# A change to a kernel

A Trainium2 kernel in raw Bass. Each change is traced through the code before it is run; then its result is given, and at the end why.

## The inputs

From the reference program:

~~~python
kernel_name = 'mk_xattn_ffn_d1_seqx_r4_43d380'
~~~

The reference program's inputs, by name, type and shape:

~~~text
x: float32 [4, 512, 512]
ctx_512: float32 [4, 512, 128]
L0_xattn_W_k: float32 [128, 128]
L0_xattn_b_k: float32 [128]
L0_xattn_ln_gamma: float32 [512]
L0_xattn_ln_beta: float32 [512]
L0_ffn_Wg: float32 [8, 512, 512]
L0_ffn_Wu: float32 [8, 512, 512]
L0_ffn_Wd: float32 [8, 512, 512]
L0_ffn_Ga: float32 [2, 512, 64]
L0_ffn_Gb: float32 [2, 64, 512]
L0_ffn_Ua: float32 [2, 512, 64]
L0_ffn_Ub: float32 [2, 64, 512]
L0_ffn_Da: float32 [2, 512, 64]
L0_ffn_Db: float32 [2, 64, 512]
L0_ffn_Wr: float32 [512, 8]
L0_ffn_temperature: float32 [1]
~~~

## The kernel

This version passes the check below. Parts that the changes do not touch are left out, as marked.

~~~python
import math
from contextlib import ExitStack
import concourse.bass as bass
from concourse import mybir
B, S, D = 4, 512, 512
C = 128
E, F, R = 8, 512, 64
P = 128
KT = D // P
FT = F // P
TT = S // P
NBLK = B
LORA_EXPERTS = 2
POSITIONS = E
# ... lines 15 to 17 left out
EARLIER = FT
UNIT_CREDIT = 2
# ... lines 20 to 29 left out
OUT_BANK = [0, 1]
SIM_BANK = [2, 3, 0, 1]
STEPS = 2 * (POSITIONS - 1)
SWAP = POSITIONS - 1
GATE, UP = 0, 1
BANK_B, BANK_C = 1, 2
COMBO = {1: 2, 2: 3, 3: 7, 4: 1, 5: 4, 6: 5, 7: 6}
C12, C11, C22, C21 = 0, 1, 2, 3
DOWN_ORDER = (0, 2, 1, 3)
LORA_JOBS = ((0, 2), (0, 0), (0, 1), (1, 2), (1, 0), (1, 1))
HALF = S // 2
FIRST, SECOND, WHOLE = slice(0, HALF), slice(HALF, S), slice(0, S)
def xattn_ffn_kernel(nc, x, xT, ctxT, wkT, bk, gamma, beta, wg, wu, wd, loraT, lora, wr, temperature, out):
# ... lines 43 to 47 left out
    with ExitStack() as ctx:
        def sb(name, shape, dt=fp32):
            return ctx.enter_context(nc.sbuf_tensor(name, shape, dt))
        def sem(name):
            return ctx.enter_context(nc.semaphore(name))
# ... lines 53 to 55 left out
        def at(name, kb, shape, dt=fp32):
            return nc.alloc_sbuf_tensor_at(name, shape, dt, offset=arena_at + int(kb * KB))
        xacc = at("xacc", 0, [P, B * TT * D])
        xT_hi = at("xT_hi", 32, [P, B * KT * S], f32r)
        xT_lo = at("xT_lo", 64, [P, B * KT * S], f32r)
# ... lines 61 to 67 left out
        mid = at("mid", 188, [P, 2, S])
        zt = at("zt", 192, [P, TT, S])
        lora_a, lora_b, lora_w = (at(name, kb, shape) for name, kb, shape in
# ... lines 71 to 77 stand in the diff
        t3_sum = at("t3_sum", 64 + 8, [P, 2 * S])
        piece = [at(f"piece{i}", kb, [P, 8, 2 * P]) for i, kb in enumerate((48, 120, 56))]
        piece_lo = [at(f"piece_lo{i}", kb, [P, 8, 2 * P], f32r) for i, kb in enumerate((48, 120, 56))]
# ... lines 81 to 84 left out
        mids = [at(f"mids{h}", kb, [P, FT, S]) for h, kb in enumerate((176, 152))]
        mids_lo = [at(f"mids_lo{h}", kb, [P, FT, S], f32r) for h, kb in enumerate((176, 152))]
        mids_hi = [at(f"mids_hi{h}", kb, [P, FT, S], f32r) for h, kb in enumerate((168, 144))]
        gates = [at(f"gates{m}", kb, [P, 4, S]) for m, kb in enumerate((192, 184))]
        p5_sb = sb("p5_sb", [P, S])
        u2_sb = at("u2_sb", 80, [P, 2, 2048])[:, :, 1792:2048]
# ... lines 91 to 97 stand in the diff
        wr_sb = sb("wr_sb", [P, KT, E])
        temp_sb = sb("temp_sb", [P, 1])
        inv_temp = sb("inv_temp", [P, 1])
# ... lines 101 to 103 left out
        fold = sb("fold", [2 * E, E])
# ... lines 105 to 125 left out
        def in_raw(first, n):
            return w_raw[:, :, :, :].rearrange("p m k c -> p (m k c)")[:, first * 512:(first + n) * 512]
        x_cols = in_raw(0, 4).rearrange("p (k i) -> p k i", k=4)
        kv = in_raw(4, 1).rearrange("p (j d) -> p j d", j=4)
# ... lines 130 to 136 stand in the diff
        ident = in_raw(10, 1)[:, 2 * C:2 * C + P]
        gamma_sb = in_raw(11, 1)
        tiles = ctx.enter_context(nc.psum_tensor("tiles", [P, 4, 512], fp32))
        gate_up = ctx.enter_context(nc.psum_tensor("gate_up", [P, 4, 512], fp32))
# ... lines 141 to 158 left out
        lora_hi = sem("lora_hi")
        lora_a_split_done = sem("lora_a_split_done")
        lora_b_split_done = sem("lora_b_split_done")
# ... lines 162 to 178 left out
        sim_mm = sem("sim_mm")
# ... lines 180 to 184 left out
        x2_ready = sem("x2_ready")
        xT_hi_ready = sem("xT_hi_ready")
        xT_lo_ready = sem("xT_lo_ready")
        logitsT_mm = sem("logitsT_mm")
        logitsT_read = sem("logitsT_read")
        logits_mm = sem("logits_mm")
# ... lines 191 to 197 left out
        hi_made = sem("hi_made")
        lo_made = sem("lo_made")
# ... lines 200 to 212 stand in the diff
        piece_summed = sem("piece_summed")
        piece_hi_made = sem("piece_hi_made")
# ... lines 215 to 218 left out
        p_mm = [None] + [sem(f"p{i}_mm") for i in range(1, 8)]
# ... lines 220 to 225 left out
        mids_hi_made = sem("mids_hi_made")
        mids_lo_made = sem("mids_lo_made")
        d_mm = sem("d_mm")
        d_added = sem("d_added")
        merged_stored = sem("merged_stored")
        def reach(eng, s, count):
            if not isinstance(count, int) or count > 0:
                eng.wait_ge(s, count)
        def tile_of(a, t):
# ... lines 235 to 240 stand in the diff
            return xT[:, a * KT * S:(a + 1) * KT * S].rearrange("p (k i) -> p k i", k=KT)
        def expert_of(k):
            s = 1 + k % SWAP
# ... lines 244 to 247 left out
        def x_operand(i, kt):
            cols = slice(kt * S, (kt + 1) * S)
            if i in (4, 5, 6):
                return tx_hi[:, i - 4, cols], tx_lo[:, i - 4, cols]
            first = {1: 0, 2: 2, 7: KT, 3: KT + 2}[i] + kt
            cols = slice(first * S, (first + 1) * S)
# ... lines 254 to 260 left out
        def _(sp):
# ... lines 262 to 270 left out
            def load_next_piece(j):
                if j < 4 * STEPS:
                    sp.wait_ge(p_mm[4], j - 2)
                    load_piece(j)
            def load_wd(k):
                sp.dma_start(wd_raw[:, :, :], weights_of(k, 2).rearrange("(k p) f -> p k f", p=P)).then_inc(wd_loaded, 16)
            def load_lora(job):
                e, m = LORA_JOBS[job]
                for rows in (slice(0, R), slice(R, 2 * R)):
                    sp.dma_start(lora_a[rows, :], loraT[m, e, :, :]).then_inc(lora_loaded, 16)
                    sp.dma_start(lora_b[rows, :], lora[m, e, :, :]).then_inc(lora_loaded, 16)
                sp.dma_start(lora_w[:, :, :], (wg, wu, wd)[m][e, :, :].rearrange("(k p) f -> p k f", p=P)).then_inc(lora_loaded, 16)
            def store_merged(job):
                e, m = LORA_JOBS[job]
                sp.wait_ge(lora_added, 2 * job + 2)
                sp.dma_start(merged[e, m, :, :].rearrange("(k p) f -> p k f", p=P), lora_w[:, :, :]).then_inc(merged_stored, 16)
# ... lines 287 to 313 left out
            for a in range(2, B):
                sp.wait_ge(kv_mm, 2 * a)
# ... lines 316 to 361 stand in the diff
        @block.gpsimd
        def _(pool):
# ... lines 364 to 366 left out
            nc.gpsimd.memset(fold[:, :], 0.0).then_inc(consts_made, 1)
# ... lines 368 to 370 left out
            nc.gpsimd.affine_select(out=below[:, :, :], in_=below[:, :, :], compare_op=ALU.is_gt, fill=0.0,
                                    base=0, pattern=[[1, E], [-1, E]], channel_multiplier=0).then_inc(masks_made, 1)
            for i in range(2):
                nc.gpsimd.affine_select(out=fold[:, :], in_=fold[:, :], compare_op=ALU.not_equal, fill=1.0,
                                        base=-i * E, pattern=[[-1, E]], channel_multiplier=1).then_inc(masks_made, 1)
# ... lines 376 to 386 left out
            def low_part(n, f, tokens=WHOLE):
                pool.wait_ge(hi_made, n * FT + f + 1 + EARLIER)
                if tokens == WHOLE:
                    pool.wait_ge(down_mm, n * TT + BLOCK_CREDIT)
                nc.gpsimd.tensor_tensor(mid_lo[:, f, tokens], mid[:, f % 2, tokens], plain(mid_hi[:, f, tokens]),
                                        ALU.subtract).then_inc(lo_made, 1)
            def first_gate_up_low_parts(pieces):
                for f in pieces:
                    cols = slice(f * P, (f + 1) * P)
                    pool.wait_ge(w_hi_made, f + 1)
                    for m in range(2):
                        ins = nc.gpsimd.tensor_tensor(w_lo[:, m, :, cols], first_raw(m)[:, :, cols],
                                                      plain(w_hi[:, m, :, cols]), ALU.subtract)
                    ins.then_inc(w_gu_ready, 1)
            def first_down_low_part(k):
                pool.wait_ge(w_hi_made, 5)
# ... lines 403 to 425 stand in the diff
            half_inverse_root(0, 2)
            first_gate_up_low_parts((1, 2, 3))
            for f in range(FT):
# ... lines 429 to 432 left out
            def first_expert(n, tokens=WHOLE):
# ... lines 434 to 436 left out
                low_part(n, 2, tokens)
                inverse_root(n + 1, 2)
                low_part(n, 3, tokens)
# ... lines 440 to 467 stand in the diff
            act.dma_start(bk_col[:, :], bk.rearrange("(d o) -> d o", o=1)).then_inc(bk_loaded, 16)
            act.wait_ge(consts_made, 4)
            nc.scalar.activation(half_less_center[:, :], neg_half[:, 0:1], ACT.Copy, scale=2 * GOLDEN_CENTER - 1)\
              .then_inc(center_made, 1)
            def split_gate_up(g, f, src):
                cols = slice(f * P, (f + 1) * P)
                for m in range(2):
                    ins = nc.scalar.activation(w_hi[:, m, :, cols], src(m)[:, :, cols], ACT.Copy)
                ins.then_inc(w_hi_made, 1)
            def split_down(src):
                nc.scalar.activation(w_hi[:, 2, :, :], src(2), ACT.Copy).then_inc(w_hi_made, 1)
            def raw(m):
                return w_raw[:, m, :, :]
            def unit(n, f, tokens=WHOLE):
# ... lines 482 to 527 left out
            def lora_high_parts(q):
                act.wait_ge(lora_loaded, 80 * q + 80)
                nc.scalar.activation(lora_a_split[:, :], lora_a[:, :], ACT.Copy).then_inc(lora_hi, 1)
                nc.scalar.activation(lora_b_hi[:, :], lora_b[:, :], ACT.Copy).then_inc(lora_hi, 1)
# ... lines 532 to 577 left out
            first_expert(B - 2, False)
            unit(B - 1, 0)
# ... lines 580 to 586 stand in the diff
                if j < 4 * STEPS:
                    act.wait_ge(piece_summed, 4 * j + 4)
                    nc.scalar.activation(piece_hi[j % 3][:, :, :], piece[j % 3][:, 1:8, :], ACT.Copy)\
                       .then_inc(piece_hi_made, 1)
            def wd_high_part(k):
                act.wait_ge(wd_loaded, 16 * k + 16)
                nc.scalar.activation(wd_hi[:, :, :], wd_raw[:, :, :], ACT.Copy).then_inc(wd_hi_made, 1)
            def copy_p1(j):
                act.wait_ge(p_mm[1], j + 1)
                reach(act, c_made[C11], j)
                nc.scalar.activation(s1_sb[:, :], gate_bank(j), ACT.Copy).then_inc(s1_made, 1)
            def copy_p5(j):
                act.wait_ge(p_mm[5], j + 1)
                reach(act, c_made[C22], j)
                nc.scalar.activation(p5_sb[:, :], gate_up[:, BANK_B, :], ACT.Copy).then_inc(p5_made, 1)
            def copy_u2(j):
                act.wait_ge(p_mm[6], j + 1)
                reach(act, c_made[C12], j)
                nc.scalar.activation(u2_sb, rows_of(gate_bank(j)), ACT.Copy).then_inc(u2_made, 1)
            def gate_silu(k, m, c):
                j = 4 * k + m
                if c == C21:
                    act.wait_ge(p_mm[4], j + 1)
                    nc.scalar.activation(gates[m][:, c, :], gate_bank(j), ACT.Silu).then_inc(gates_made, 1)
                else:
                    act.wait_ge(c_made[c], j + 1)
                    nc.scalar.activation(gates[m][:, c, :], gates[m][:, c, :], ACT.Silu).then_inc(gates_made, 1)
            def mid_high_part(k, m, c):
# ... lines 615 to 701 stand in the diff
        def _(dve):
            dve.sem_inc(mid_made, UNIT_CREDIT)
# ... lines 704 to 780 left out
            def add_attention(a, ts=range(TT)):
                for t in ts:
# ... lines 783 to 785 left out
                    nc.vector.scalar_tensor_tensor(tile_of(a, t), zt[:, t, :], rsum[:, t:t + 1], tile_of(a, t),
                                                   ALU.mult, ALU.add).then_inc(x2_ready, 1)
            def ln2_stats(a):
                dve.wait_ge(x2_ready, a * TT + TT)
                set_eps(2, 0, LN_EPS)
                for t in range(TT):
                    nc.vector.bn_stats(bn[:, t, :], tile_of(a, t)).then_inc(bn_done[2], 1)
# ... lines 793 to 799 stand in the diff
                nc.vector.tensor_scalar(z[:, :, :], banks[:, 3, 0:TT * E].rearrange("p (t e) -> p t e", t=TT),
                                        1.0, None, ALU.mult).then_inc(logits_read, 1)
            def router(a):
                count = [0]
                def step(ins):
                    ins.then_inc(router_dve, 1)
                    count[0] += 1
                    dve.wait_ge(router_dve, a * ROUTER_STEPS + count[0])
# ... lines 808 to 837 left out
            def unit(n, f, tokens=WHOLE):
                u = n * FT + f + EARLIER
                dve.wait_ge(silu_made, u + 1)
                dve.wait_ge(lo_made, u - 1 + UNIT_CREDIT)
                nc.vector.tensor_tensor(mid[:, f % 2, tokens], silu[:, f % 2, tokens], gate_up[:, 2 * (f % 2) + 1, tokens],
                                        ALU.mult).then_inc(mid_made, 1)
# ... lines 844 to 862 left out
            def lora_a_low_part(job):
                dve.wait_ge(lora_hi, 2 * job + 2)
                nc.vector.tensor_tensor(lora_a_split[R:2 * R, :], lora_a[R:2 * R, :], plain(lora_a_split[R:2 * R, :]),
                                        ALU.subtract).then_inc(lora_a_split_done, 1)
            def add_lora(job):
                dve.wait_ge(lora_mm, job + 1)
                for h in range(2):
                    part = lora_w[:, 2 * h:2 * h + 2, :]
                    nc.vector.tensor_tensor(part, part, tiles[:, 2 * h:2 * h + 2, :], ALU.add).then_inc(lora_added, 1)
# ... lines 872 to 883 left out
            def piece_low_part(j):
                if j >= 4 * STEPS:
                    return
                dve.wait_ge(piece_hi_made, j + 1)
                for first, last in ((1, 5), (5, 8)):
                    ins = nc.vector.tensor_tensor(piece_lo[j % 3][:, first:last, :], piece[j % 3][:, first:last, :],
                                                  plain(piece_hi[j % 3][:, first - 1:last - 1, :]), ALU.subtract)
                ins.then_inc(piece_ready, 1)
            def wd_low_part(k):
                dve.wait_ge(wd_hi_made, k + 1)
                for h in range(2):
                    part = slice(2 * h, 2 * h + 2)
                    ins = nc.vector.tensor_tensor(wd_lo[:, part, :], wd_raw[:, part, :], plain(wd_hi[:, part, :]),
                                                  ALU.subtract)
                ins.then_inc(wd_ready, 1)
# ... lines 899 to 919 left out
            def make_mid(k, m, c):
# ... lines 921 to 923 left out
                if c == C21:
                    dve.wait_ge(p_mm[4], j + 1)
                    nc.vector.tensor_tensor(target, gates[m][:, c, :], gate_bank(j), ALU.mult).then_inc(mids_made, 1)
                else:
                    dve.wait_ge(c_made[c], j + 1)
                    nc.vector.tensor_tensor(target, gates[m][:, c, :], target, ALU.mult).then_inc(mids_made, 1)
            def add_down(k, h):
                b, s = 2 * (k // SWAP) + h, 1 + k % SWAP
                for t in range(TT):
                    dve.wait_ge(d_mm, 8 * k + 4 * h + t + 1)
                    nc.vector.scalar_tensor_tensor(tile_of(b, t), tiles[:, t, :],
                                                   rw[:, (b * TT + t) * E + s:(b * TT + t) * E + s + 1], tile_of(b, t),
# ... lines 936 to 949 stand in the diff
              .then_inc(ctx_centered_made, 1)
            dve.wait_ge(kv_mm, 1)
            nc.vector.tensor_scalar(kv, gate_up[:, 2, :].rearrange("p (j d) -> p j d", j=4), 1.0 / S, None, ALU.mult)\
# ... lines 953 to 955 left out
            nc.vector.reciprocal(inv_temp[:, :], temp_sb[:, :]).then_inc(inv_temp_made, 1)
# ... lines 957 to 1021 left out
                accumulate(n, n, 0)
# ... lines 1023 to 1141 stand in the diff
            def three_passes(dst, w_h, w_l, x_h, x_l, first, last):
                nc.tensor.matmul(dst, w_h, x_h, start=first, stop=False)
                nc.tensor.matmul(dst, w_h, x_l, start=False, stop=False)
                return nc.tensor.matmul(dst, w_l, x_h, start=False, stop=last)
            def project_kv(a):
                pe.wait_ge(ctx_centered_made, a + 1)
                for j in range(4):
                    ins = nc.tensor.matmul(gate_up[:, 2, j * C:(j + 1) * C], ctx_centered[:, j * P:(j + 1) * P], wkT_sb,
                                           start=True, stop=True)
                ins.then_inc(kv_mm, 1)
            def project_kvT(a):
                nc.tensor.matmul(gate_up[:, 3, :], wkT_sb, ctxT_sb, start=True, stop=True).then_inc(kv_mm, 1)
            def transpose_tile(dst, src):
                for k in range(KT):
                    ins = nc.tensor.transpose(dst[:, k * P:(k + 1) * P], src[:, k * P:(k + 1) * P], ident[:, :])
# ... lines 1157 to 1164 left out
            def scores(a, t):
                pe.wait_ge(kvT_ready, a + 1)
                pe.wait_ge(outT_ready, 2 * a + (1 if t < 2 else 2))
                nc.tensor.matmul(tiles[:, SIM_BANK[t], :], outT[:, t * P:(t + 1) * P], kvT, start=True, stop=True)\
                  .then_inc(sim_mm, 1)
# ... lines 1170 to 1172 left out
            def route(a, banks):
                for k in range(KT):
                    nc.tensor.matmul(banks[0:2 * E, 2, :], wr_split[:, k, :], block_of(xT_hi, a)[:, k, :],
                                     start=(k == 0), stop=False)
                    ins = nc.tensor.matmul(banks[0:2 * E, 2, :], wr_split[:, k, :], block_of(xT_lo, a)[:, k, :],
                                           start=False, stop=(k == KT - 1))
                ins.then_inc(logitsT_mm, 1)
# ... lines 1180 to 1186 stand in the diff
                pe.wait_ge(mid_made, n * FT + f - 1 + EARLIER + UNIT_CREDIT)
                p = f % 2
                cols = slice(f * P, (f + 1) * P)
# ... lines 1190 to 1227 left out
            def product(j, i, dst, first=False, last=False):
                hi, lo = piece_hi[j % 3], piece_lo[j % 3]
                for kt in range(2):
# ... lines 1231 to 1235 left out
                    ins = nc.tensor.matmul(dst, w_h, x_l, start=False, stop=last and kt == 1, skip_group_check=True)
                ins.then_inc(p_mm[i], 1)
            def fourth(j):
                pe.wait_ge(c_made[C22], j + 1)
                product(j, 4, gate_bank(j), last=True)
            def quad(j, pending):
# ... lines 1242 to 1245 left out
                if j >= 2:
                    before = j - 2
                    if before % 4 < 2:
                        pe.wait_ge(gates_made, 8 * (before // 4) + 4 * (before % 4) + 4)
# ... lines 1250 to 1262 stand in the diff
                pe.wait_ge(s1_made, j + 1)
# ... lines 1264 to 1289 stand in the diff
                if r == 0:
                    pe.wait_ge(acc_done, B * TT + BLOCK_CREDIT)
                if h == 0 and k < len(LORA_JOBS):
                    pe.wait_ge(lora_added, 2 * k + 2)
                for i, f in enumerate(DOWN_ORDER):
                    pe.wait_ge(mids_lo_made, 8 * k + 2 * i + 2 - h)
                    for t in range(TT):
# ... lines 1297 to 1299 left out
                        ins = three_passes(tiles[:, t, :], mids_hi[h][:, f, toks], mids_lo[h][:, f, toks],
# ... lines 1301 to 1431 left out
~~~

## The check

Each version is built for the chip and then run in the instruction-level simulator with its race detector on. The run must end, and the outputs must be finite and agree with the reference within bounds. A version can fail by a data race, a semaphore race, a deadlock, NaN or inf, wrong values, a read of memory that it has not written, or a refusal by the build. The simulator fills memory that was never written with NaN and refuses most reads of bytes that still belong to an earlier tile.

## Change 1, to the kernel above

~~~diff
--- before.py
+++ after.py
@@ -71,7 +71,9 @@
                                   (("lora_a", 16, [P, S]), ("lora_b", 20, [P, S]), ("lora_w", 24, [P, 4, S])))
         lora_a_split, lora_b_hi, lora_b_lo = (at(name, kb, [P, S], f32r) for name, kb in
                                               (("lora_a_split", 18), ("lora_b_hi", 22), ("lora_b_lo", 20)))
-        x_sums = at("x_sums", 16, [P, 4, 2 * S])
+        x_back = at("x_back", 16, [P, 4, 2 * S])
+        xT_hi_again = at("xT_hi_again", 32, [P, B * KT * S])
+        xT_lo_again = at("xT_lo_again", 64, [P, B * KT * S])
         tx_hi = at("tx_hi", 96, [P, 3, 2 * S], f32r)
         tx_lo = at("tx_lo", 108, [P, 3, 2 * S], f32r)
         tx_sum = at("tx_sum", 108, [P, 3, 2 * S])
@@ -91,7 +93,8 @@
         beta_at = nc.sbuf_base + (-nc.sbuf_base) % 32
         beta_sb = sb("beta_sb", [P, S])
         s1_sb = nc.alloc_sbuf_tensor_at("s1_sb", [P, S], fp32, offset=beta_at)
-        x_spill = nc.dram_tensor("x_spill", [2, P, KT * S], fp32, kind="Internal").ap()
+        x_spill = nc.dram_tensor("x_spill", [2, 2, P, KT * S], fp32, kind="Internal").ap()
+        x21_spill = nc.dram_tensor("x21_spill", [P, 2 * S], fp32, kind="Internal").ap()
         acc_spill = nc.dram_tensor("acc_spill", [P, 2 * TT * D], fp32, kind="Internal").ap()
         merged = nc.dram_tensor("merged", [LORA_EXPERTS, 3, 512, 512], fp32, kind="Internal").ap()
         bk_col = sb("bk_col", [P, 1])
@@ -130,7 +133,8 @@
         kvT = in_raw(5, 1)
         ctxT_sb = in_raw(6, 1)
         outT = in_raw(7, 1)
-        logitsT = in_raw(8, 1)[0:2 * E, :]
+        logitsT_early = in_raw(8, 1)[0:2 * E, :]
+        logitsT_last = in_raw(4, 1)[0:2 * E, :]
         ctx_centered = in_raw(9, 1)
         xn = [x_cols[:, t, :] for t in range(TT)]
         wkT_sb = in_raw(10, 1)[:, C:2 * C]
@@ -200,13 +204,14 @@
         down_mm = sem("down_mm")
         acc_done = sem("acc_done")
         stored = sem("stored")
-        x_staged = sem("x_staged")
         x_stored = sem("x_stored")
+        x21_stored = sem("x21_stored")
+        x_back_loaded = sem("x_back_loaded")
+        x_again = {product: sem(f"x_again{product}") for product in (1, 2, 3)}
         sums_made = sem("sums_made")
         t_made = sem("t_made")
         t_hi_made = sem("t_hi_made")
         x_ready = sem("x_ready")
-        x_sums_loaded = sem("x_sums_loaded")
         acc_stored = sem("acc_stored")
         acc_loaded = sem("acc_loaded")
         piece_loaded = [sem(f"piece_loaded{i}") for i in range(3)]
@@ -235,6 +240,8 @@
             return xacc[:, bass.ds((a * TT + t) * D, D)]
         def plain(ap):
             return ap.bitcast(fp32)
+        def logitsT_of(a):
+            return logitsT_last if a == B - 1 else logitsT_early
         def first_raw(m):
             return first_raw_all[:, (1 + m) * KT * S:(2 + m) * KT * S].rearrange("p (k i) -> p k i", k=KT)
         def block_of(xT, a):
@@ -316,46 +323,80 @@
                 load_context(a)
                 sp.wait_ge(transposed, (a - 1) * TT)
                 load_xT(a)
-            sp.wait_ge(x_staged, TT)
-            sp.dma_start(x_spill[0, :, :], zt[:, :, :].rearrange("p t c -> p (t c)")).then_inc(x_stored, 16)
+            def store_x(a):
+                sp.wait_ge(xT_lo_ready, (a + 1) * TT)
+                for part, xT_part in enumerate((xT_hi, xT_lo)):
+                    sp.dma_start(x_spill[a - 2, part, :, :], plain(xT_part[:, a * KT * S:(a + 1) * KT * S])).then_inc(x_stored, 16)
+            def quadrant(b, part, first):
+                return x_spill[b, part, :, first * S:(first + 2) * S]
+            def load_back(slot, source):
+                sp.dma_start(x_back[:, slot, :], source).then_inc(x_back_loaded, 16)
+            def load_again(b, first, product):
+                sp.wait_ge(p_mm[product], 4 * SWAP)
+                cols = slice((b * KT + first) * S, (b * KT + first + 2) * S)
+                for part, xT_part in enumerate((xT_hi_again, xT_lo_again)):
+                    sp.dma_start(xT_part[:, cols], quadrant(b, part, first)).then_inc(x_again[product], 16)
+            store_x(B - 2)
             sp.wait_ge(gu_mm, EARLIER + (B - 1) * FT)
+            sp.wait_ge(x_stored, 32)
             load_piece(0)
-            sp.wait_ge(x_staged, 2 * TT)
-            sp.dma_start(x_spill[1, :, :], zt[:, :, :].rearrange("p t c -> p (t c)")).then_inc(x_stored, 16)
+            store_x(B - 1)
             sp.wait_ge(gu_mm, EARLIER + B * FT)
             load_piece(1)
+            sp.wait_ge(x_stored, 64)
             load_piece(2)
             sp.wait_ge(acc_done, BLOCK_CREDIT + B * TT)
             load_wd(0)
             sp.dma_start(acc_spill, xacc[:, 2 * TT * D:]).then_inc(acc_stored, 16)
+            load_next_piece(3)
             sp.wait_ge(acc_stored, 16)
-            for k in range(STEPS):
+            load_lora(0)
+            load_next_piece(4)
+            load_next_piece(5)
+            store_merged(0)
+            for k in range(1, STEPS):
                 if k < len(LORA_JOBS):
-                    reach(sp, merged_stored, 16 * k)
+                    sp.wait_ge(merged_stored, 16 * k)
                     load_lora(k)
                 if k == SWAP - 1:
                     sp.wait_ge(merged_stored, 16 * len(LORA_JOBS))
-                    sp.wait_ge(x_stored, 32)
-                    for h in range(2):
-                        sp.dma_start(x_sums[:, 2 * h:2 * h + 2, :].rearrange("p g c -> p (g c)"), x_spill[h, :, :])\
-                          .then_inc(x_sums_loaded, 16)
-                if k > 0:
-                    load_next_piece(4 * k + 2)
+                    load_back(0, quadrant(1, 0, 0))
+                    load_back(1, quadrant(1, 1, 0))
+                    load_back(2, quadrant(0, 0, 2))
+                    load_back(3, quadrant(0, 1, 2))
+                load_next_piece(4 * k + 2)
                 if k == SWAP:
                     sp.wait_ge(d_mm, 8 * k)
                     load_wd(k)
                     for i in range(2 * TT):
                         store_out(i, 8 * (k - 1) + i + 1)
-                    sp.wait_ge(x_ready, 11)
+                    sp.wait_ge(x_ready, 8)
                     sp.dma_start(xacc[:, 2 * TT * D:], acc_spill).then_inc(acc_loaded, 16)
                 load_next_piece(4 * k + 3)
+                if k == SWAP - 1:
+                    sp.wait_ge(sums_made, 6)
+                    load_back(1, quadrant(0, 0, 0))
+                    load_back(3, quadrant(0, 1, 0))
+                    sp.dma_start(x21_spill, x_back[:, 2, :]).then_inc(x21_stored, 16)
                 load_next_piece(4 * k + 4)
-                if k not in (0, SWAP):
+                if k == SWAP - 1:
+                    sp.wait_ge(sums_made, 7)
+                    sp.wait_ge(x21_stored, 16)
+                    load_back(3, quadrant(1, 0, 2))
+                    load_back(2, quadrant(1, 1, 2))
+                if k != SWAP:
                     sp.wait_ge(d_mm, 8 * k)
                     load_wd(k)
+                if k == SWAP - 1:
+                    sp.wait_ge(sums_made, 8)
+                    load_back(2, x21_spill)
                 load_next_piece(4 * k + 5)
                 if k < len(LORA_JOBS):
                     store_merged(k)
+                if k == SWAP - 1:
+                    load_again(0, 0, 1)
+                    load_again(1, 2, 3)
+                    load_again(0, 2, 2)
             for i in range(2 * TT):
                 store_out(2 * TT + i, 8 * (STEPS - 1) + i + 1)
             sp.wait_ge(stored, 16 * B * TT)
@@ -403,23 +444,6 @@
                 ins = nc.gpsimd.tensor_tensor(w_lo[:, 2, k, :], first_raw(2)[:, k, :], plain(w_hi[:, 2, k, :]), ALU.subtract)
                 if k == FT - 1:
                     ins.then_inc(w_d_ready, 1)
-            def lora_b_low_part(job):
-                pool.wait_ge(lora_hi, 2 * job + 2)
-                nc.gpsimd.tensor_tensor(lora_b_lo[:, :], lora_b[:, :], plain(lora_b_hi[:, :]), ALU.subtract)\
-                  .then_inc(lora_b_split_done, 1)
-            def stage(a):
-                for k in range(KT):
-                    nc.gpsimd.tensor_tensor(zt[:, k, :], plain(block_of(xT_hi, a)[:, k, :]), plain(block_of(xT_lo, a)[:, k, :]),
-                                            ALU.add).then_inc(x_staged, 1)
-            def x_sum(to, a, first):
-                cols = slice((a * KT + first) * S, (a * KT + first + 2) * S)
-                nc.gpsimd.tensor_tensor(tx_sum[:, to, :], plain(xT_hi[:, cols]), plain(xT_lo[:, cols]), ALU.add)\
-                  .then_inc(sums_made, 1)
-            def mid_low_part(k, m, c):
-                pool.wait_ge(mids_hi_made, 8 * k + 4 * m + c + 1)
-                h, f = 1 if c in (C12, C22) else 0, m if c in (C12, C11) else m + 2
-                nc.gpsimd.tensor_tensor(mids_lo[h][:, f, :], mids[h][:, f, :], plain(mids_hi[h][:, f, :]), ALU.subtract)\
-                  .then_inc(mids_lo_made, 1)
             half_inverse_root(0, 1)
             half_inverse_root(1, 1)
             first_gate_up_low_parts((0,))
@@ -440,28 +464,8 @@
             first_expert(0, SECOND)
             for n in range(1, B - 1):
                 first_expert(n)
-            pool.wait_ge(x2_ready, B * TT)
-            stage(B - 2)
-            pool.wait_ge(xT_lo_ready, B * TT)
-            pool.wait_ge(x_stored, 16)
-            stage(B - 1)
-            low_part(B - 1, 0)
-            low_part(B - 1, 1)
-            pool.wait_ge(transposed, B * TT)
-            pool.wait_ge(logits_mm, B)
-            x_sum(0, 1, 0)
-            x_sum(1, 0, 0)
-            low_part(B - 1, 2)
-            x_sum(2, 1, 2)
-            low_part(B - 1, 3)
-            pool.wait_ge(t_made, 2)
-            x_sum(0, 0, 2)
-            for k in range(STEPS):
-                if k < len(LORA_JOBS):
-                    lora_b_low_part(k)
-                for m in range(2):
-                    for c in (C12, C11, C22, C21):
-                        mid_low_part(k, m, c)
+            for f in range(FT):
+                low_part(B - 1, f)
         @block.scalar
         def _(act):
             act.dma_start(wkT_sb, wkT).then_inc(wk_loaded, 16)
@@ -580,7 +584,7 @@
             unit(B - 1, 1)
             router_functions(B - 1)
             unit(B - 1, 2)
-            def t_high_part(to, source, i, made):
+            def t_high_part(to, source, made):
                 act.wait_ge(t_made, made)
                 nc.scalar.activation(to, source, ACT.Copy).then_inc(t_hi_made, 1)
             def piece_high_part(j):
@@ -615,87 +619,86 @@
                 act.wait_ge(mids_made, 8 * k + 4 * m + c + 1)
                 h, f = 1 if c in (C12, C22) else 0, m if c in (C12, C11) else m + 2
                 nc.scalar.activation(mids_hi[h][:, f, :], mids[h][:, f, :], ACT.Copy).then_inc(mids_hi_made, 1)
+            t_high_part(tx_hi[:, 1, :], tx_sum[:, 1, :], 1)
             unit(B - 1, 3)
+            t_high_part(xT_hi[:, KT * S:KT * S + 2 * S], t3_sum[:, :], 2)
+            act.wait_ge(logits_mm, B)
+            t_high_part(tx_hi[:, 2, :], tx_sum[:, 2, :], 3)
+            t_high_part(tx_hi[:, 0, :], tx_sum[:, 0, :], 4)
             piece_high_part(0)
-            t_high_part(tx_hi[:, 1, :], tx_sum[:, 1, :], 5, 1)
-            t_high_part(xT_hi[:, KT * S:KT * S + 2 * S], t3_sum[:, :], 7, 2)
-            t_high_part(tx_hi[:, 2, :], tx_sum[:, 2, :], 6, 3)
-            t_high_part(tx_hi[:, 0, :], tx_sum[:, 0, :], 4, 4)
-            act.wait_ge(x_staged, 2 * TT)
+            piece_high_part(1)
+            act.wait_ge(x_stored, 64)
             for k in range(STEPS):
                 j = 4 * k
+                lora = k < len(LORA_JOBS)
                 if k == SWAP:
-                    act.wait_ge(x_sums_loaded, 32)
                     mid_high_part(k - 1, 1, C12)
                     mid_high_part(k - 1, 1, C11)
+                    act.wait_ge(p_mm[5], j)
+                    t_high_part(tx_hi[:, 1, :], x_back[:, 1, :], 5)
                     mid_high_part(k - 1, 1, C22)
-                    act.wait_ge(p_mm[1], j)
-                    nc.scalar.activation(xT_hi[:, 0:2 * S], x_sums[:, 0, :], ACT.Copy).then_inc(t_hi_made, 1)
+                    act.wait_ge(p_mm[6], j)
+                    t_high_part(tx_hi[:, 2, :], x_back[:, 3, :], 7)
+                    mid_high_part(k - 1, 1, C21)
+                    act.wait_ge(p_mm[7], j)
+                    t_high_part(xT_hi[:, KT * S:KT * S + 2 * S], x_back[:, 0, :], 6)
+                    act.wait_ge(p_mm[4], j)
+                    t_high_part(tx_hi[:, 0, :], x_back[:, 2, :], 8)
                     piece_high_part(j + 1)
-                    t_high_part(tx_hi[:, 1, :], tx_sum[:, 1, :], 5, 5)
-                    t_high_part(tx_hi[:, 2, :], tx_sum[:, 2, :], 6, 6)
-                    act.wait_ge(p_mm[3], j)
-                    nc.scalar.activation(xT_hi[:, (KT + 2) * S:2 * KT * S], x_sums[:, 3, :], ACT.Copy).then_inc(t_hi_made, 1)
-                    act.wait_ge(p_mm[2], j)
-                    nc.scalar.activation(xT_hi[:, 2 * S:KT * S], x_sums[:, 1, :], ACT.Copy).then_inc(t_hi_made, 1)
-                    t_high_part(xT_hi[:, KT * S:KT * S + 2 * S], t3_sum[:, :], 7, 7)
-                    mid_high_part(k - 1, 1, C21)
-                    t_high_part(tx_hi[:, 0, :], tx_sum[:, 0, :], 4, 8)
+                if k in (0, SWAP):
+                    copy_p1(j)
+                    copy_p5(j)
+                    copy_u2(j)
+                    for c in (C12, C11, C22):
+                        gate_silu(k, 0, c)
+                    copy_p1(j + 1)
                     piece_high_part(j + 2)
-                elif k == 0:
-                    piece_high_part(1)
-                else:
-                    mid_high_part(k - 1, 1, C12)
-                copy_p1(j)
-                if k not in (0, SWAP):
-                    mid_high_part(k - 1, 1, C11)
-                    mid_high_part(k - 1, 1, C22)
-                copy_p5(j)
-                if k not in (0, SWAP):
-                    piece_high_part(j + 1)
-                    mid_high_part(k - 1, 1, C21)
-                copy_u2(j)
-                for c in (C12, C11, C22):
-                    gate_silu(k, 0, c)
-                if k != SWAP:
-                    piece_high_part(j + 2)
-                if k in (0, SWAP):
-                    copy_p1(j + 1)
                     copy_p5(j + 1)
                     gate_silu(k, 0, C21)
                     copy_u2(j + 1)
+                    wd_high_part(k)
                     for c in (C12, C11, C22):
                         gate_silu(k, 1, c)
-                    piece_high_part(j + 3)
-                    if k < len(LORA_JOBS):
-                        lora_high_parts(k)
                     copy_p1(j + 2)
                     copy_p5(j + 2)
                     gate_silu(k, 1, C21)
                     copy_u2(j + 2)
+                    piece_high_part(j + 3)
+                    if lora:
+                        lora_high_parts(k)
                 else:
-                    gate_silu(k, 0, C21)
+                    mid_high_part(k - 1, 1, C12)
+                    copy_p1(j)
+                    mid_high_part(k - 1, 1, C11)
+                    copy_p5(j)
+                    mid_high_part(k - 1, 1, C22)
+                    copy_u2(j)
+                    mid_high_part(k - 1, 1, C21)
+                    piece_high_part(j + 1)
+                    for c in (C12, C11, C22, C21):
+                        gate_silu(k, 0, c)
+                    piece_high_part(j + 2)
                     copy_p1(j + 1)
                     copy_p5(j + 1)
+                    copy_u2(j + 1)
                     piece_high_part(j + 3)
-                    copy_u2(j + 1)
                     for c in (C12, C11, C22, C21):
                         gate_silu(k, 1, c)
-                    if k < len(LORA_JOBS):
+                    if lora:
                         lora_high_parts(k)
                     copy_p1(j + 2)
                     copy_p5(j + 2)
+                    copy_u2(j + 2)
                     piece_high_part(j + 4)
-                    copy_u2(j + 2)
-                wd_high_part(k)
+                    wd_high_part(k)
                 for c in (C12, C11, C22):
                     mid_high_part(k, 0, c)
                 copy_p1(j + 3)
                 copy_p5(j + 3)
+                copy_u2(j + 3)
+                mid_high_part(k, 0, C21)
                 if k in (0, SWAP):
                     piece_high_part(j + 4)
-                mid_high_part(k, 0, C21)
-                copy_u2(j + 3)
             for c in (C12, C11, C22, C21):
                 mid_high_part(STEPS - 1, 1, c)
         @block.vector
@@ -793,7 +796,7 @@
                 spread(2, mv3, a, 1.0, LN_EPS)
             def read_logitsT(a, banks):
                 dve.wait_ge(logitsT_mm, a + 1)
-                nc.vector.tensor_scalar(logitsT, banks[0:2 * E, 2, :], inv_temp[0:2 * E, 0:1], None, ALU.mult)\
+                nc.vector.tensor_scalar(logitsT_of(a), banks[0:2 * E, 2, :], inv_temp[0:2 * E, 0:1], None, ALU.mult)\
                   .then_inc(logitsT_read, 1)
             def read_logits(a, banks):
                 dve.wait_ge(logits_mm, a + 1)
@@ -936,14 +939,25 @@
                                                    ALU.mult, ALU.add).then_inc(d_added, 1)
             def difference(to, left, right):
                 nc.vector.tensor_tensor(to, left, right, ALU.subtract).then_inc(t_made, 1)
-            def x_low_half(count, to, source, hi):
-                dve.wait_ge(t_hi_made, count)
+            def t_low_part(made, to, source, hi):
+                dve.wait_ge(t_hi_made, made)
                 nc.vector.tensor_tensor(to, source, plain(hi), ALU.subtract).then_inc(x_ready, 1)
-            def t_low_part(count, i):
-                if i == 7:
-                    x_low_half(count, xT_lo[:, KT * S:KT * S + 2 * S], t3_sum[:, :], xT_hi[:, KT * S:KT * S + 2 * S])
-                else:
-                    x_low_half(count, tx_lo[:, i - 4, :], tx_sum[:, i - 4, :], tx_hi[:, i - 4, :])
+            t3 = slice(KT * S, KT * S + 2 * S)
+            def x_sum(to, a, first):
+                cols = slice((a * KT + first) * S, (a * KT + first + 2) * S)
+                nc.vector.tensor_tensor(tx_sum[:, to, :], plain(xT_hi[:, cols]), plain(xT_lo[:, cols]), ALU.add)\
+                  .then_inc(sums_made, 1)
+            def back_sum(to, other, loaded):
+                dve.wait_ge(x_back_loaded, 16 * loaded)
+                nc.vector.tensor_tensor(x_back[:, to, :], x_back[:, to, :], x_back[:, other, :], ALU.add).then_inc(sums_made, 1)
+            def mid_low_part(k, m, c):
+                dve.wait_ge(mids_hi_made, 8 * k + 4 * m + c + 1)
+                h, f = 1 if c in (C12, C22) else 0, m if c in (C12, C11) else m + 2
+                nc.vector.tensor_tensor(mids_lo[h][:, f, :], mids[h][:, f, :], plain(mids_hi[h][:, f, :]), ALU.subtract)\
+                  .then_inc(mids_lo_made, 1)
+            def lora_b_low_part(job):
+                nc.vector.tensor_tensor(lora_b_lo[:, :], lora_b[:, :], plain(lora_b_hi[:, :]), ALU.subtract)\
+                  .then_inc(lora_b_split_done, 1)
             context_sum(0)
             dve.wait_ge(ctx_sum_made, 1)
             nc.vector.tensor_scalar(ctx_centered, ctxT_sb, float(S), neg_ctx_sum[:, 0:1], ALU.mult, ALU.add)\
@@ -1023,119 +1037,153 @@
             first_expert(0, True, SECOND)
             first_expert(1, True)
             first_expert(B - 2, False)
+            dve.wait_ge(sim_mm, B * TT)
+            x_sum(0, 1, 0)
+            x_sum(1, 0, 0)
+            dve.wait_ge(sums_made, 2)
+            difference(tx_sum[:, 1, :], tx_sum[:, 0, :], tx_sum[:, 1, :])
             unit(B - 1, 0)
             read_logitsT(B - 1, tiles)
+            dve.wait_ge(transposed, B * TT)
+            x_sum(2, 1, 2)
+            dve.wait_ge(sums_made, 3)
+            difference(t3_sum[:, :], tx_sum[:, 2, :], tx_sum[:, 0, :])
             unit(B - 1, 1)
+            dve.wait_ge(t_made, 2)
+            difference(tx_sum[:, 2, :], tx_sum[:, 2, :], tx_sum[:, 1, :])
             read_logits(B - 1, tiles)
+            x_sum(0, 0, 2)
             router(B - 1)
             unit(B - 1, 2)
-            piece_sums(0)
-            dve.wait_ge(sums_made, 2)
-            difference(tx_sum[:, 1, :], tx_sum[:, 0, :], tx_sum[:, 1, :])
-            unit(B - 1, 3)
-            piece_low_part(0)
-            dve.wait_ge(sums_made, 3)
-            difference(t3_sum[:, :], tx_sum[:, 2, :], tx_sum[:, 0, :])
-            dve.wait_ge(t_made, 1)
-            difference(tx_sum[:, 2, :], tx_sum[:, 2, :], tx_sum[:, 1, :])
-            t_low_part(1, 5)
             dve.wait_ge(sums_made, 4)
             dve.wait_ge(t_made, 3)
             difference(tx_sum[:, 0, :], tx_sum[:, 0, :], tx_sum[:, 2, :])
-            t_low_part(3, 6)
-            t_low_part(2, 7)
-            t_low_part(4, 4)
+            piece_sums(0)
+            t_low_part(1, tx_lo[:, 1, :], tx_sum[:, 1, :], tx_hi[:, 1, :])
+            unit(B - 1, 3)
+            t_low_part(3, tx_lo[:, 2, :], tx_sum[:, 2, :], tx_hi[:, 2, :])
+            t_low_part(2, xT_lo[:, t3], t3_sum[:, :], xT_hi[:, t3])
+            t_low_part(4, tx_lo[:, 0, :], tx_sum[:, 0, :], tx_hi[:, 0, :])
+            piece_low_part(0)
             piece_sums(1)
+            piece_low_part(1)
             dve.wait_ge(rw_ready, B)
             accumulate(B - 1, B - 1, 0)
-            piece_low_part(1)
             for k in range(STEPS):
                 j = 4 * k
+                lora = k < len(LORA_JOBS)
                 if k > 0:
                     combine(k - 1, UP, 1, C22)
                     make_mid(k - 1, 1, C11)
+                    mid_low_part(k - 1, 1, C12)
                     make_mid(k - 1, 1, C22)
+                    mid_low_part(k - 1, 1, C11)
+                if k == SWAP:
+                    dve.wait_ge(x_back_loaded, 16 * 9)
+                    dve.wait_ge(t_made, 7)
+                    difference(x_back[:, 2, :], x_back[:, 2, :], x_back[:, 3, :])
+                    mid_low_part(k - 1, 1, C22)
+                    make_mid(k - 1, 1, C21)
+                    t_low_part(5, tx_lo[:, 1, :], x_back[:, 1, :], tx_hi[:, 1, :])
+                    t_low_part(6, tx_lo[:, 2, :], x_back[:, 3, :], tx_hi[:, 2, :])
+                    mid_low_part(k - 1, 1, C21)
+                    t_low_part(7, xT_lo[:, t3], x_back[:, 0, :], xT_hi[:, t3])
                     piece_sums(j + 1)
-                if k == SWAP:
-                    dve.wait_ge(x_sums_loaded, 32)
-                    dve.wait_ge(p_mm[5], j)
-                    difference(tx_sum[:, 1, :], x_sums[:, 2, :], x_sums[:, 0, :])
-                    dve.wait_ge(p_mm[6], j)
-                    dve.wait_ge(t_made, 5)
-                    difference(tx_sum[:, 2, :], x_sums[:, 3, :], tx_sum[:, 1, :])
-                    dve.wait_ge(p_mm[7], j)
-                    difference(t3_sum[:, :], x_sums[:, 3, :], x_sums[:, 2, :])
+                    t_low_part(8, tx_lo[:, 0, :], x_back[:, 2, :], tx_hi[:, 0, :])
+                    piece_low_part(j + 1)
+                    add_down(k - 1, 0)
+                    add_down(k - 1, 1)
+                elif k > 0:
+                    mid_low_part(k - 1, 1, C22)
                     make_mid(k - 1, 1, C21)
-                    dve.wait_ge(t_made, 6)
-                    difference(tx_sum[:, 0, :], x_sums[:, 1, :], tx_sum[:, 2, :])
-                    piece_low_part(j + 1)
-                    x_low_half(5, xT_lo[:, 0:2 * S], x_sums[:, 0, :], xT_hi[:, 0:2 * S])
-                    t_low_part(6, 5)
-                    t_low_part(7, 6)
-                    x_low_half(8, xT_lo[:, (KT + 2) * S:2 * KT * S], x_sums[:, 3, :], xT_hi[:, (KT + 2) * S:2 * KT * S])
-                    x_low_half(9, xT_lo[:, 2 * S:KT * S], x_sums[:, 1, :], xT_hi[:, 2 * S:KT * S])
-                    t_low_part(10, 7)
-                    t_low_part(11, 4)
-                    add_down(k - 1, 0)
+                    piece_sums(j + 1)
+                if k in (0, SWAP):
+                    for c in (C12, C11, C22):
+                        combine(k, GATE, 0, c)
                     piece_sums(j + 2)
                     piece_low_part(j + 2)
-                    add_down(k - 1, 1)
-                elif k > 0:
-                    make_mid(k - 1, 1, C21)
+                    combine(k, GATE, 1, C12)
+                    combine(k, GATE, 1, C11)
+                    wd_low_part(k)
+                    combine(k, GATE, 1, C22)
+                    piece_sums(j + 3)
+                    if lora:
+                        lora_a_low_part(k)
+                        lora_b_low_part(k)
+                    combine(k, UP, 0, C12)
+                    piece_low_part(j + 3)
+                else:
+                    combine(k, GATE, 0, C12)
+                    mid_low_part(k - 1, 1, C21)
+                    combine(k, GATE, 0, C11)
+                    combine(k, GATE, 0, C22)
                     piece_low_part(j + 1)
-                if k == 0:
-                    dve.wait_ge(lo_made, UNIT_CREDIT + EARLIER + B * FT)
-                for c in (C12, C11, C22):
-                    combine(k, GATE, 0, c)
-                if k != SWAP:
                     piece_sums(j + 2)
                     piece_low_part(j + 2)
-                if k not in (0, SWAP):
+                    if k == SWAP - 1:
+                        back_sum(0, 1, 4)
+                        back_sum(2, 3, 4)
                     if k == SWAP + 1:
                         dve.wait_ge(acc_loaded, 16)
                     add_down(k - 1, 0)
                     piece_sums(j + 3)
+                    combine(k, GATE, 1, C12)
+                    combine(k, GATE, 1, C11)
                     piece_low_part(j + 3)
-                for c in (C12, C11, C22):
-                    combine(k, GATE, 1, c)
-                if k in (0, SWAP):
-                    piece_sums(j + 3)
-                    piece_low_part(j + 3)
-                    if k < len(LORA_JOBS):
+                    combine(k, GATE, 1, C22)
+                    if k == SWAP - 1:
+                        back_sum(1, 3, 6)
+                        dve.wait_ge(sums_made, 7)
+                        difference(x_back[:, 1, :], x_back[:, 0, :], x_back[:, 1, :])
+                        back_sum(3, 2, 8)
+                        dve.wait_ge(sums_made, 8)
+                        difference(x_back[:, 0, :], x_back[:, 3, :], x_back[:, 0, :])
+                        dve.wait_ge(t_made, 6)
+                        difference(x_back[:, 3, :], x_back[:, 3, :], x_back[:, 1, :])
+                    add_down(k - 1, 1)
+                    if lora:
                         lora_a_low_part(k)
-                else:
-                    add_down(k - 1, 1)
+                        lora_b_low_part(k)
                     piece_sums(j + 4)
-                    if k < len(LORA_JOBS):
-                        lora_a_low_part(k)
-                    piece_low_part(j + 4)
+                    combine(k, UP, 0, C12)
                 if k == 0:
                     dve.wait_ge(down_mm, BLOCK_CREDIT + B * TT)
-                else:
-                    dve.wait_ge(d_mm, 8 * k)
-                combine(k, UP, 0, C12)
                 combine(k, UP, 0, C11)
                 make_mid(k, 0, C12)
                 combine(k, UP, 0, C22)
                 make_mid(k, 0, C11)
+                mid_low_part(k, 0, C12)
                 make_mid(k, 0, C22)
-                if k < len(LORA_JOBS):
-                    add_lora(k)
-                wd_low_part(k)
+                mid_low_part(k, 0, C11)
                 if k in (0, SWAP):
+                    if lora:
+                        add_lora(k)
+                    mid_low_part(k, 0, C22)
                     piece_sums(j + 4)
-                make_mid(k, 0, C21)
-                if k in (0, SWAP):
+                    make_mid(k, 0, C21)
                     piece_low_part(j + 4)
+                else:
+                    piece_low_part(j + 4)
+                    mid_low_part(k, 0, C22)
+                    wd_low_part(k)
+                    if lora:
+                        add_lora(k)
+                    make_mid(k, 0, C21)
                 combine(k, UP, 1, C12)
+                mid_low_part(k, 0, C21)
                 combine(k, UP, 1, C11)
                 make_mid(k, 1, C12)
-            combine(STEPS - 1, UP, 1, C22)
-            make_mid(STEPS - 1, 1, C11)
-            make_mid(STEPS - 1, 1, C22)
-            make_mid(STEPS - 1, 1, C21)
-            add_down(STEPS - 1, 0)
-            add_down(STEPS - 1, 1)
+            k = STEPS - 1
+            combine(k, UP, 1, C22)
+            make_mid(k, 1, C11)
+            mid_low_part(k, 1, C12)
+            make_mid(k, 1, C22)
+            mid_low_part(k, 1, C11)
+            mid_low_part(k, 1, C22)
+            make_mid(k, 1, C21)
+            mid_low_part(k, 1, C21)
+            add_down(k, 0)
+            add_down(k, 1)
         @block.tensor
         def _(pe):
             pe.sem_inc(down_mm, BLOCK_CREDIT)
@@ -1180,7 +1228,7 @@
             def logits(a, banks):
                 pe.wait_ge(logitsT_read, a + 1)
                 for t in range(TT):
-                    ins = nc.tensor.matmul(banks[:, 3, t * E:(t + 1) * E], logitsT[:, t * P:(t + 1) * P], fold[:, :],
+                    ins = nc.tensor.matmul(banks[:, 3, t * E:(t + 1) * E], logitsT_of(a)[:, t * P:(t + 1) * P], fold[:, :],
                                            start=True, stop=True)
                 ins.then_inc(logits_mm, 1)
             def unit(n, b, f, tokens=WHOLE, tiles_made=None):
@@ -1250,13 +1298,13 @@
                     else:
                         pe.wait_ge(mids_made, 8 * (before // 4) + 4 * (before % 4 - 2) + 4)
                 if swap:
-                    pe.wait_ge(x_ready, 5)
+                    pe.wait_ge(x_again[1], 32)
                 product(j, 1, gate_bank(j), first=True)
                 reach(pe, c_made[C12], j)
                 if start:
                     pe.wait_ge(x_ready, 1)
                 if swap:
-                    pe.wait_ge(x_ready, 6)
+                    pe.wait_ge(x_ready, 5)
                 product(j, 5, gate_up[:, BANK_B, :], first=True)
                 if pending:
                     fourth(j - 1)
@@ -1264,26 +1312,26 @@
                 if start:
                     pe.wait_ge(x_ready, 2)
                 if swap:
-                    pe.wait_ge(x_ready, 7)
+                    pe.wait_ge(x_ready, 6)
                 product(j, 6, gate_bank(j))
                 pe.wait_ge(p5_made, j + 1)
                 if swap:
-                    pe.wait_ge(x_ready, 8)
+                    pe.wait_ge(x_again[3], 32)
                 product(j, 3, gate_up[:, BANK_B, :], last=True)
                 reach(pe, c_made[C11], j)
                 if swap:
-                    pe.wait_ge(x_ready, 9)
+                    pe.wait_ge(x_again[2], 32)
                 product(j, 2, gate_up[:, BANK_C, :], first=True, last=True)
                 pe.wait_ge(u2_made, j + 1)
                 if start:
                     pe.wait_ge(x_ready, 3)
                 if swap:
-                    pe.wait_ge(x_ready, 10)
+                    pe.wait_ge(x_ready, 7)
                 product(j, 7, gate_bank(j))
                 if start:
                     pe.wait_ge(x_ready, 4)
                 if swap:
-                    pe.wait_ge(x_ready, 11)
+                    pe.wait_ge(x_ready, 8)
             def down_half(k, h, pending):
                 pe.wait_ge(wd_ready, k + 1)
                 r = 2 * k + h
~~~

### Trace

1. Hunks in order.
- `x_sums` becomes `x_back` (KB 16–32). New fp32 names `xT_hi_again` (KB 32–64) and `xT_lo_again` (KB 64–96) lie over `xT_hi` and `xT_lo`.
- `x_spill` becomes [2, 2, P, 2048]; `x21_spill` is new.
- `logitsT_last` goes in raw slot 4, chosen by `logitsT_of`.
- `x_staged` and `x_sums_loaded` go; `x21_stored`, `x_back_loaded` and `x_again[1..3]` come.
- SP: `store_x`, `load_back`, `load_again`; step k = 0 peeled.
- Pool loses `stage`, `x_sum`, `mid_low_part` and `lora_b_low_part`.
- ACT is reordered; the swap high parts read `x_back`.
- DVE takes over Pool's work, adds `back_sum`, and drops the `lo_made`, `d_mm` and swap `p_mm` waits.
- PE: swap waits are renumbered.

Constants: SWAP = 7, STEPS = 14, swap at j = 28; `load_back` runs at k = 6.

2. `x_back_loaded`. Can a wait pass on the wrong increments?
- Loads 1–4 give 64, the threshold of `back_sum(0, 1, 4)` and `back_sum(2, 3, 4)`.
- Loads 5–6 wait `sums_made` 6, which those two sums produce; threshold 96.
- Loads 7–8 wait `sums_made` 7, from `back_sum(1, 3, 6)`; threshold 128.
- Load 9 waits `sums_made` 8; threshold 144.

The Trainium skill, "DMA: Bandwidth & Descriptors", warns that two DMAs in flight on one semaphore can fill each other's count. Each batch here issues only after the consumer of the previous full count.

`x_stored`: 32 is waited before `store_x(B - 1)` issues, then 64. `x_again[p]`: two DMAs, wait 32. `sums_made`: four `x_sum` and four `back_sum`, all on DVE, 1 to 8.

3. Slots of `x_back`. Write A = block(1, first 0), Bq = (0, 0), Cq = (1, 2), Dq = (0, 2), counted within the pair.
- Sum 5: slot 0 = A. Sum 6: slot 2 = Dq.
- Loads 5–6 overwrite slots 1 and 3, whose readers are sums 5 and 6 (`sums_made` 6).
- The store of slot 2 follows the same wait.
- Sum 7: slot 1 = Bq. `t_made` 5: slot 1 = A − Bq.
- Load 7 into slot 3 follows sum 7. Load 8 into slot 2 follows `x21_stored` 16.
- Sum 8: slot 3 = Cq. `t_made` 6: slot 0 = Cq − A. `t_made` 7: slot 3 = Cq − (A − Bq), after `wait_ge(t_made, 6)`.
- Load 9 restores Dq after sum 8. `t_made` 8: slot 2 = Dq − slot 3, after waits on 144 and `t_made` 7.

These equal the old operands for products 5, 7, 6 and 4.

4. High and low parts at the swap. ACT's `t_hi_made` 5..8 are tx1 (slot 1), tx2 (slot 3), t3 (slot 0), tx0 (slot 2), with `t_made` waits 5, 7, 6, 8. DVE's `t_low_part(5..8)` uses the same slots, so `x_ready` 5..8 feed products 5, 6, 7, 4, as PE now waits.

The `p_mm` waits for products 5, 6, 7, 4 at count 28 now sit on ACT, and DVE's low writes follow through `t_hi_made`. At the start, `t_hi_made` 1..4 are tx1, t3, tx2, tx0, and DVE's order 1, 3, 2, 4 gives `x_ready` for products 5, 6, 7, 4.

5. Other users of KB 16–32. The first `load_back` follows `merged_stored` 96, which ends all six LoRA jobs. The `acc_spill` reload waits `x_ready` 8, the last read of `x_back`. `load_lora(0)` follows `acc_stored` 16.

6. Spill sources. `store_x(a)` waits `xT_lo_ready` (a+1)·4 and reads KB 48–56 and 80–88 (block 2), KB 56–64 and 88–96 (block 3). Who overwrites these?
- `piece[0]` at KB 48: `load_piece(0)` follows `x_stored` 32.
- `piece[2]` at KB 56: `load_piece(2)` follows `x_stored` 64.
- `u2_sb` (KB 87–88, 95–96): `act.wait_ge(x_stored, 64)` precedes `copy_u2(0)`.

The placement of `piece_hi` is left out. `piece_high_part(0)` and `(1)` follow `piece_summed`, and so their loads.

7. `load_again`. (0, 0, 1) writes columns 0–1024, product 1's operand; (1, 2, 3) writes 3072–4096, product 3's; (0, 2, 2) writes 1024–2048, product 2's. Each waits `p_mm[product]` 28, the last old reader. Both sides are fp32, so an SP DMA without a cast is legal.

The bytes are written under `xT_hi_again` and `xT_lo_again`. PE reads them through `x_operand`, which the diff leaves unchanged; its return line is left out, and the new names appear only in `load_again`. PE therefore reads `xT_hi` and `xT_lo` where another name wrote last. The check refuses reads of bytes belonging to an earlier tile; here the reader is the earlier name. The in-place low parts do write under one name and PE reads that same name (`tx_lo`, `piece_lo`). Whether this cross-name read is refused, the Trainium skill does not say. The values are the f32r-rounded parts, copied unchanged.

8. Early `x_sum` on DVE. `tx_sum` slots are KB 108, 112, 116; `tx_hi` slots KB 96, 100, 104.

Pool formerly waited `transposed` 16 and `logits_mm` 4 before any write there, and `tx_hi` was written later still. That fits `w_raw` starting at KB 96 with 2 KB slots, though its placement is left out. On that reading:
- Slots 6–9 (`ctxT_sb`, `outT`, early logits, `ctx_centered`) are KB 108–116. `sim_mm` 16 covers the last read of `outT`; `logits(2)` precedes DVE's `read_logits(2)`, whose position is left out.
- Slots 10–11 (`ident`, `gamma_sb`) are KB 116–120; `transposed` 16 precedes `x_sum(2, 1, 2)`.
- `logitsT_last` in slot 4 is KB 104, so `tx_hi[:, 2]`; ACT waits `logits_mm` 4 just before that write.
- `tx_hi[:, 1]` covers `xn[2]`, `xn[3]` (KB 100–104). ACT writes it after `t_made` 1 and `unit(3, 2)`, which waits on block 3's matmuls and so its transposes.

The waits match this layout slot for slot.

9. `t3_sum` overwrites `xT_lo` block 1, columns 0–1024 of that block (KB 72–76). The reader `x_sum(0, 1, 0)` is covered by `sums_made` 3. Product 7's operand is rewritten before its first use.

Does `x_sum(0, 0, 2)` overwrite slot 0 under `t_made` 2? `wait_ge(t_made, 2)` comes before it.

`xT_hi` t3 is written by ACT after `t_made` 2, past `x_sum(0, 1, 0)`.

10. Moved and dropped waits.
- `lora_b_low_part` lost its `lora_hi` wait, but follows `lora_a_low_part`, which waits 2·job+2 on the same queue.
- `mid_low_part` order per half is C12, C11, C22, C21, so the counts of `mids_lo_made` are kept.
- `d_mm` 8k: `add_down(k - 1, 1)` ends on 8(k−1)+4+3+1 = 8k and precedes `combine(k, UP, 0, C12)` in both branches.
- At k = 0, `combine(0, UP, 0, C12)` now precedes `down_mm` and writes `mids[1]` at KB 152. It waits on quad 2; PE's issue order is left out.
- The `lo_made` wait guarded `gates[1]` (KB 184–192) over `mid` (188). PE's last `down` consumes the low parts; that body is left out.

11. Deadlock at k = 6. SP: loads 1–4, pieces 26, 27, then `sums_made` 6. DVE reaches those sums after `piece_low_part(26)`. Sum 7 follows `piece_low_part(27)`; SP issues loads 5–6 without needing more. Piece 28 waits `p_mm[4]` 26, the fourth product of quad 25, before loads 7–8. That needs `c_made[C22]` 26 from `combine(6, GATE, 1, C22)`, issued before sum 7. If it is pending inside quad 26, it needs `c_made[C12]` 26 and piece 26, both earlier. `load_again` waits count 28, quad 27, needing nothing from k = 7. No cycle.

12. Weighing. Semaphores, `x_back` slots and values close on printed lines. Open points are the cross-name read in step 7 and the k = 0 waits in step 10, both resting on unprinted lines. The riskiest new access is `load_again` into live operand bytes, ordered by `sp.wait_ge(p_mm[product], 4 * SWAP)` and `pe.wait_ge(x_again[..], 32)`. A pass is forecast.

Verdict before the run: it passes the check (chance of passing: 62 in 100).

### Result

The version read memory that it had not written, or went out of bounds.

~~~text
RuntimeError: Attempt to read data for sbuf tensor xT_hi_50 (id: 8) accessed memory that's potentially conflicting with
  - xT_hi_again_68 (line 57, 
~~~

## Trying a fix

Step 7 left this cross-name read open. The message refuses a read under `xT_hi` of bytes last written under `xT_hi_again`, its line 57; the rest is cut. `xT_lo_again` repeats the slip. Each reloaded quadrant needs an f32r write under the operand's own name, which idle Pool can supply.

~~~diff
--- before.py
+++ after.py
@@ -209,4 +209,5 @@
         x_back_loaded = sem("x_back_loaded")
         x_again = {product: sem(f"x_again{product}") for product in (1, 2, 3)}
+        x_again_made = sem("x_again_made")
         sums_made = sem("sums_made")
         t_made = sem("t_made")
@@ -467,4 +468,9 @@
             for f in range(FT):
                 low_part(B - 1, f)
+            for product, first in ((1, 0), (3, KT + 2), (2, 2)):
+                pool.wait_ge(x_again[product], 32)
+                cols = slice(first * S, (first + 2) * S)
+                nc.gpsimd.tensor_copy(xT_hi[:, cols], xT_hi_again[:, cols]).then_inc(x_again_made, 1)
+                nc.gpsimd.tensor_copy(xT_lo[:, cols], xT_lo_again[:, cols]).then_inc(x_again_made, 1)
         @block.scalar
         def _(act):
@@ -1299,5 +1305,5 @@
                         pe.wait_ge(mids_made, 8 * (before // 4) + 4 * (before % 4 - 2) + 4)
                 if swap:
-                    pe.wait_ge(x_again[1], 32)
+                    pe.wait_ge(x_again_made, 2)
                 product(j, 1, gate_bank(j), first=True)
                 reach(pe, c_made[C12], j)
@@ -1317,9 +1323,9 @@
                 pe.wait_ge(p5_made, j + 1)
                 if swap:
-                    pe.wait_ge(x_again[3], 32)
+                    pe.wait_ge(x_again_made, 4)
                 product(j, 3, gate_up[:, BANK_B, :], last=True)
                 reach(pe, c_made[C11], j)
                 if swap:
-                    pe.wait_ge(x_again[2], 32)
+                    pe.wait_ge(x_again_made, 6)
                 product(j, 2, gate_up[:, BANK_C, :], first=True, last=True)
                 pe.wait_ge(u2_made, j + 1)
~~~

Pool reads each quadrant under the name that the DMA wrote and rewrites it in place under the name that PE reads. The counts 2, 4 and 6 follow the reload order 1, 3, 2, and no wait forms a cycle. Rounding parts already rounded should keep their values. The risks are one more semaphore, the f32r output of `tensor_copy` on Pool, and a later fault that the abort hid. A pass is likely. Chance of passing: 80 in 100.

The patched version passed the check.

The run confirms that reads of `xT_hi` and `xT_lo` pass once Pool has written them by name; no chip ran it. The patch quiets the check: each `tensor_copy` puts the same values back in the same bytes. It adds six Pool copies, and PE's wait now includes them. The try's "needs an f32r write" goes beyond the message, which objects to the name.

## Why change 1 failed

The rule comes from the check and the message: the simulator refuses most reads under one tensor of bytes last written under another. Before the change, ACT's `Copy` wrote `xT_hi` by name at the swap and `x_low_half` wrote `xT_lo`.

By the code only the checker objects: the `p_mm` and `x_again` waits already order each reload after its last old reader and before PE's read, and the copied parts arrive unchanged. No chip run is shown.

The trace in hindsight. Step 7 found the place: "PE therefore reads `xT_hi` and `xT_lo` where another name wrote last." It then weakened the rule with "here the reader is the earlier name", as if the refusal might strike only a newer tensor reading an older one's bytes, and left the question open. The message shows the reverse order refused too. The evidence pointed there: the step noted that `tx_lo` and `piece_lo` are read under the name that wrote them, and the swap code that the diff removes wrote `xT_hi` and `xT_lo` by name.

Step 12 left this point resting "on unprinted lines". The return line of `x_operand` is indeed left out, but a line that the diff does not touch cannot use a new name. The diff shows the two new names written and never read, so the mismatch holds on every schedule and outranked a pass.

The counts in steps 2 to 6 and 11 hold on recount. The k = 0 waits left open in step 10 stand unchanged in the patched version, which passed.

To carry over. When a change writes live SBUF bytes through a second tensor that overlaps them, check that the next reader uses the name that wrote last; correct semaphores do not satisfy the simulator's ownership check. Either write under the reader's own name, or let the reader use the name that wrote last, or rewrite the bytes under the reader's name and make the reader wait for that rewrite.
